# A change to a kernel

A Trainium2 kernel in raw Bass. Each change is traced through the code before it is run; then its result is given, and at the end why.

## The inputs

From the reference program:

~~~python
kernel_name = 'mk_adj_resnorm_d2_adj_r2_1db261'
~~~

The reference program's inputs, by name, type and shape:

~~~text
x: float32 [4096, 64]
adj: int32 [4096, 4096]
L0_gnn_W: float32 [64, 64]
L0_gnn_a: float32 [128, 1]
L1_gnn_Qw: float32 [64, 512]
L1_gnn_Qb: float32 [512]
L1_gnn_Kw: float32 [64, 512]
L1_gnn_Kb: float32 [512]
L1_gnn_Vw: float32 [64, 512]
L1_gnn_Vb: float32 [512]
L1_gnn_a: float32 [8, 1024, 8]
L1_gnn_Pw: float32 [512, 64]
L1_gnn_Pb: float32 [64]
~~~

## The kernel

This version passes the check below. Parts that the changes do not touch are left out, as marked.

~~~python
from contextlib import ExitStack
import concourse.bass as bass
from concourse import mybir
F32 = mybir.dt.float32
BF16 = mybir.dt.bfloat16
I8 = mybir.dt.int8
I32 = mybir.dt.int32
ALU = mybir.AluOpType
ACT = mybir.ActivationFunctionType
AX = mybir.AxisListType
P = 128
N = 4096
F = 64
NT = N // P
H = 8
TYPES = 8
KINDS = TYPES + 1
KH = KINDS * H
D1 = F * H
DC = D1 // P
# ... lines 21 to 24 left out
IB0 = 1024
IT0 = IB0 // P
UNIT = 512
UNITS = N // UNIT
HALF_J = 2
# ... lines 30 to 35 stand in the diff
HG = 4
GROUPS = H // HG
VISITS = NB1 * GROUPS
PAIRS = HG // 2
UNROLL = 4
# ... lines 41 to 43 left out
def gat_program(nc, x, xT, adj, w0, w0T, a12, qwT, qb, kwT, kb, vwT, vb, a_cat, pw, pb, out):
# ... lines 45 to 56 left out
    with ctx:
        def sb(name, shape, dt, stack=ctx):
            return stack.enter_context(nc.sbuf_tensor(name, shape, dt))
        def sem(name):
            return ctx.enter_context(nc.semaphore(name))
        g.sb, g.sem = sb, sem
        g.ident = sb("ident", [P, P], F32)
        g.ident_b = sb("ident_b", [P, P], BF16)
# ... lines 65 to 95 stand in the diff
    def __init__(self, eng, semaphore):
        self.eng, self.semaphore, self.count = eng, semaphore, 0
    def __call__(self, instruction):
        self.count += 1
        instruction.then_inc(self.semaphore, 1)
# ... lines 101 to 103 left out
def over_columns(ap, shape):
    return ap.unsqueeze(2).to_broadcast(shape)
def load_adj(sp, g, b, u):
    rows = g.adj[bass.ds(b * IB0, IB0), u * UNIT:(u + 1) * UNIT]
    sp.dma_start(g.raw[:, u % RAW, :, :], rows.rearrange("(t p) j -> p t j", p=P)).then_inc(g.raw_loaded[u % RAW], 16)
# ... lines 109 to 114 left out
def prepare(nc, g):
    sem = g.sem
    tau0, x0_w, r0_bc = g.tau0, g.x0_w, g.r0_bc
# ... lines 118 to 125 left out
    fold_in, pe_xsum, xsum_copied, pe_hsum = sem("fold_in"), sem("pe_xsum"), sem("xsum_copied"), sem("pe_hsum")
    NP = H // 2
    with ExitStack() as local:
# ... lines 129 to 133 left out
        f2_max = g.sb("f2_max", [P, 1], F32, local)
        beta1 = g.sb("beta1", [1, 1], F32, local)
        beta = g.sb("beta", [P, 1], F32, local)
        expo = g.sb("expo", [P, 3, NT], F32, local)
        r0 = g.sb("r0", [P, NT], F32, local)
# ... lines 139 to 144 stand in the diff
        vb_sb = g.sb("vb_sb", [F, H], F32, local)
        vb_bc = g.sb("vb_bc", [F, H, P], F32, local)
        pw_sb = g.sb("pw_sb", [F, H, F], F32, local)
        pb_sb = g.sb("pb_sb", [1, F], F32, local)
        xsum = g.sb("xsum", [F, P], F32, local)
        ps = [local.enter_context(nc.psum_tensor(f"prep_ps{i}", [P, BANK], F32)) for i in range(8)]
# ... lines 151 to 164 left out
        def _(sp):
            for dst, src in first_inputs:
                sp.dma_start(dst, src).then_inc(loaded, 16)
# ... lines 168 to 172 left out
            row = g.r0_dram.rearrange("t p -> (t p)").unsqueeze(0)
            sp.dma_start(r0_bc[:], row.to_broadcast([P, N])).then_inc(r_bcast, 16)
            sp.wait_ge(r_bcast, 16)
        @block.gpsimd
        def _(pool):
            pool.memset(g.ident[:], 0.0).then_inc(consts, 1)
# ... lines 179 to 185 left out
            for k in range(KINDS):
                code = k if k < TYPES else -1
                pool.memset(g.neg_kind[:, k:k + 1], float(-code)).then_inc(consts, 1)
        CONSTS = 6 + KINDS
        @block.scalar
        def _(act):
            with nc.allow_non_contiguous_dma(reason="biases of one column"):
                for dst, src in weights:
                    act.dma_start(dst, src).then_inc(w_loaded, 16)
            act.wait_ge(expo_ready, 1)
            nc.scalar.activation(r0[:], expo[:, 0, :], ACT.Exp).then_inc(exps_done, 1)
            nc.scalar.activation(tau0[:], expo[:, 1, :], ACT.Exp).then_inc(exps_done, 1)
            nc.scalar.activation(w_0[:], expo[:, 2, :], ACT.Exp).then_inc(exps_done, 1)
        @block.vector
        def _(dve):
# ... lines 201 to 204 left out
            nc.vector.tensor_copy(wa[:], ps[0][0:F, 0:2]).then_inc(wa_copied, 1)
            dve.wait_ge(pe_f, 1)
            step(nc.vector.tensor_copy(f12[:].rearrange("p t c -> p (t c)"), ps[1][:, 0:2 * NT]))
            nc.vector.tensor_reduce(f2_max[:], f12[:, :, 1], AX.X, ALU.max).then_inc(f_copied, 1)
            dve.wait_ge(pe_maxT, 1)
            nc.vector.tensor_reduce(beta1[:], ps[5][0:1, 0:P], AX.X, ALU.max).then_inc(max_row, 1)
# ... lines 211 to 215 left out
            nc.vector.tensor_scalar(expo[:, 1, :], expo[:, 2, :], -(1.0 - SLOPE0), None,
                                    ALU.mult).then_inc(expo_ready, 1)
            dve.wait_ge(pe_rT, 1)
            nc.vector.tensor_copy(r0T[:], ps[0][0:NT, 128:256]).then_inc(r_copied, 1)
            dve.wait_ge(exps_done, 3)
            dve.wait_ge(loaded, 16 * len(first_inputs))
            step(nc.vector.tensor_tensor(x0_w[:], g.x_sb[:], over_columns(w_0[:], [P, NT, F]), ALU.mult))
            step(nc.vector.tensor_copy(g.w0_rep[:], over_columns(w_0[:], [P, NT, 32])))
            dve.wait_ge(consts, CONSTS)
            step(nc.vector.tensor_reduce(g.den_rows[:], g.ident[:, 0:P:32], AX.X, ALU.add))
            dve.wait_ge(w_loaded, 16 * len(weights))
# ... lines 227 to 232 stand in the diff
            nc.vector.tensor_copy(xsum[:], ps[6][0:F, 0:P]).then_inc(xsum_copied, 1)
# ... lines 234 to 241 stand in the diff
                                           ps[3][rows, 0:NP * F].rearrange("p (q c) -> p q c", q=NP)))
                step(nc.vector.tensor_copy(
                    g.vp_fold[rows, :, 2 * F + s:2 * F + s + 1],
                    over_rows(g.ident[rows, (s + 1) * F - 1:(s + 1) * F], [F, NP, 1])))
            step(nc.vector.tensor_copy(g.out_bias[:], ps[4][:, 0:F]))
        @block.tensor
        def _(pe):
            pe.wait_ge(loaded, 16 * len(first_inputs))
            nc.tensor.matmul(ps[0][0:F, 0:2], w0T_sb[:], a12_sb[:], start=True, stop=True).then_inc(pe_wa, 1)
            pe.wait_ge(wa_copied, 1)
            for t in range(NT):
                last = nc.tensor.matmul(ps[1][:, 2 * t:2 * t + 2], xT_sb[:, t * P:(t + 1) * P], wa[:],
                                        start=True, stop=True)
            last.then_inc(pe_f, 1)
            pe.wait_ge(consts, CONSTS)
            pe.wait_ge(f_copied, 1)
            nc.tensor.transpose(ps[5][0:1, 0:P], f2_max[:], g.ident[:]).then_inc(pe_maxT, 1)
            pe.wait_ge(max_row, 1)
            nc.tensor.matmul(ps[5][:, P:P + 1], g.ones[0:1, :], beta1[:], start=True, stop=True).then_inc(pe_beta, 1)
            pe.wait_ge(exps_done, 1)
            nc.tensor.transpose(ps[0][0:NT, 128:256], r0[:], g.ident[:]).then_inc(pe_rT, 1)
            for t in range(NT):
                last = nc.tensor.matmul(ps[6][0:F, 0:P], g.x_sb[:, t, :], g.ones[:], start=(t == 0),
                                        stop=(t == NT - 1))
            last.then_inc(pe_xsum, 1)
# ... lines 267 to 277 stand in the diff
                                 start=True, stop=True)
            nc.tensor.matmul(ps[4][:, 0:F], g.ones[0:1, :], pb_sb[:], start=True, stop=False)
            for h in range(H):
                last = nc.tensor.matmul(ps[4][:, 0:F], vb_bc[:, h, :], pw_sb[:, h, :], start=False,
                                        stop=(h == H - 1))
            last.then_inc(pe_fold, 1)
def layer0(nc, g):
    sem = g.sem
    code_ready = sem("code_ready")
    squared = sem("squared")
    transposed = sem("transposed")
    dense_ready = sem("dense_ready")
    t_ready = sem("t0_ready")
# ... lines 291 to 312 stand in the diff
                for u in range(first, UNITS):
                    sp.wait_ge(code_ready, b * UNITS + (u + 1 - RAW))
                    load_adj(sp, g, b, u)
            load_block(0, RAW)
            with sp.Fori(1, NB0) as b:
                load_block(b, 0)
        @block.vector
        def _(dve):
            dve.sem_inc(t_ready, T_CREDIT)
            def clip(b, u):
                unit = b * UNITS + u
                dve.wait_ge(g.raw_loaded[u % RAW], b * (16 * UNITS // RAW) + 16 * (u // RAW + 1))
                dve.wait_ge(squared, unit + 1)
                dve.wait_ge(transposed, 2 * unit + 2)
                nc.vector.tensor_scalar(code[:, u % 2, :, :].rearrange("p t j -> p (t j)"),
                                        g.raw[:, u % RAW, :, :].rearrange("p t j -> p (t j)"),
# ... lines 329 to 347 stand in the diff
                            clip(b + 1, 0)
            clip(0, 0)
            with dve.Fori(0, NB0 - 1) as b:
                block_of_targets(b, False)
            block_of_targets(NB0 - 1, True)
        @block.scalar
        def _(act):
# ... lines 355 to 357 left out
            with act.Fori(0, NB0) as b:
                for u in range(UNITS):
                    unit = b * UNITS + u
                    for n in range(2):
                        half = unit * 2 + n
                        act.wait_ge(transposed, half + 1 + CREDIT)
                        act.wait_ge(codes_stored[n], 16 * unit + 16)
                        act.wait_ge(t_ready, half * HALF_J + HALF_J)
# ... lines 366 to 371 stand in the diff
                                                 accum_out=g.off_sum[:, bass.ds(unit, 1)]).then_inc(squared, 1)
                        act.wait_ge(codes_out, half + 1)
                        rows = (u * 2 + n) * HALF_J * P
                        dst = g.codes_dram[rows:rows + HALF_J * P, bass.ds(b * IB0, IB0)]
                        act.dma_start(dst.rearrange("(a p) i -> p a i", p=P),
# ... lines 377 to 389 stand in the diff
        def _(pe):
            pe.sem_inc(transposed, CREDIT)
            pe.sem_inc(multiplied, 2)
            def transpose(b, u, n):
                half = (b * UNITS + u) * 2 + n
                if n == 0:
# ... lines 396 to 401 stand in the diff
                        last = nc.tensor.transpose(tp[:, n, a, t * P:(t + 1) * P], code[:, u % 2, t, j:j + P],
                                                   g.ident_b[:])
                last.then_inc(transposed, 1)
# ... lines 405 to 411 stand in the diff
                    for a in range(HALF_J):
                        nc.tensor.matmul(u_ps[a * F:(a + 1) * F, 0, c:c + BANK], g.x0_w[:, jt + a, :],
                                         t0[:, n, a, c:c + BANK], start=(jt == 0), stop=(jt == NT - HALF_J))
                for c in range(0, IB0, BANK):
                    for a in range(HALF_J):
                        r = (jt + a) % 4 * 32
                        last = nc.tensor.matmul(u_ps[r:r + 32, 1, c:c + BANK], g.w0_rep[:, jt + a, :],
                                                t0[:, n, a, c:c + BANK], start=(jt < 4), stop=(jt >= NT - 4))
                last.then_inc(multiplied, 1)
            order = [(u, n) for u in range(UNITS) for n in range(2)]
            def block_of_targets(b, last_block):
                for m, (u, n) in enumerate(order):
                    if m + 1 < HALVES:
                        transpose(b, *order[m + 1])
# ... lines 426 to 439 stand in the diff
                block_of_targets(b, False)
            block_of_targets(NB0 - 1, True)
def between(nc, g):
    sem = g.sem
    dve_step, tables_step = sem("between_dve_step"), sem("tables_dve_step")
    elu_in, elu_exp = sem("elu_in"), sem("elu_exp")
    centered, squares, var_ready, root = sem("centered0"), sem("squares0"), sem("var0"), sem("root0")
    ones_set, one_copied = sem("ones_set"), sem("x1_one_copied")
    x1_ready, xT_made, xT_copied = sem("x1_ready"), sem("x1T_made"), sem("x1T_copied")
    s_made, s_copied = sem("s_made"), sem("s_copied")
# ... lines 450 to 456 stand in the diff
        z = g.sb("z", [P, NT], F32, local)
        den = g.sb("den", [P, NT], F32, local)
# ... lines 459 to 465 stand in the diff
        beta_d = g.sb("beta_d", [KH, KH], F32, local)
        beta_r = g.sb("beta_r", [P, KH], F32, local)
        e_r_all = g.sb("e_r", [P, NT * KH], F32, local)
# ... lines 469 to 479 stand in the diff
            def table(ap):
                return ap[:, 0:NT * wide].rearrange("p (t c) -> p t c", c=wide)
            s12 = s12_all[:, 0:NT * 2 * wide].rearrange("p (t s c) -> p t s c", s=2, c=wide)
            return wide, s12, table(e_r_all), table(e_t_all), table(e_c_all)
# ... lines 484 to 512 stand in the diff
            nc.vector.tensor_tensor(ha[:], ha[:], over_columns(z[:], [P, NT, F]), ALU.subtract).then_inc(centered, 1)
            dve.wait_ge(squares, 1)
            step(nc.vector.tensor_reduce(den[:], hb[:], AX.X, ALU.add))
            nc.vector.tensor_scalar(den[:], den[:], 1.0 / F, EPS, ALU.mult, ALU.add).then_inc(var_ready, 1)
# ... lines 517 to 526 stand in the diff
                wide, s12, e_r, e_t, e_c = tables(kinds)
                tiles, groups = score_groups(wide)
                for n in range(groups):
                    m = min(tiles, NT - n * tiles)
                    dve.wait_ge(s_made, n + 1)
                    nc.vector.tensor_copy(s12[:, n * tiles:n * tiles + m, :, :].rearrange("p t s c -> p (t s c)"),
                                          ps[n % BANKS][:, 0:m * 2 * wide]).then_inc(s_copied, 1)
                dve.wait_ge(s_copied, groups)
                nc.vector.tensor_reduce(b_max[:, 0:wide], s12[:, :, 1, :].rearrange("p t c -> p c t"), AX.X,
                                        ALU.max).then_inc(max_ready, 1)
                dve.wait_ge(max_made, 1)
                step(nc.vector.tensor_reduce(beta_col[0:wide, :], ps[7][0:wide, 0:P], AX.X, ALU.max))
                nc.vector.tensor_scalar(beta_d[0:wide, 0:wide], g.ident[0:wide, 0:wide], beta_col[0:wide, :], None,
                                        ALU.mult).then_inc(beta_diag, 1)
                dve.wait_ge(beta_made, 1)
                step(nc.vector.tensor_copy(beta_r[:, 0:wide], ps[7][:, P:P + wide]))
                shape = [P, NT, wide]
# ... lines 544 to 546 left out
                step(nc.vector.tensor_tensor(e_t, s12[:, :, 1, :], over_rows(beta_r[:, 0:wide], shape),
                                             ALU.subtract))
                nc.vector.tensor_scalar(e_t, e_t, -LIMIT, None, ALU.max).then_inc(expo_ready, 1)
                step(nc.vector.tensor_reduce(m_max[:], e_c.rearrange("p t (k h) -> p t h k", h=H), AX.X, ALU.max))
                for k in range(kinds):
                    cols = slice(k * H, (k + 1) * H)
# ... lines 553 to 568 stand in the diff
            nc.scalar.activation(rec[:], den[:], ACT.Sqrt).then_inc(root, 1)
            act.wait_ge(x1_ready, 1)
            nc.scalar.activation(x1_one[:, :, 0:F - 1], g.x1[:, :, 0:F - 1], ACT.Copy).then_inc(one_copied, 1)
            act.wait_ge(flag_row, 1)
            def program(kinds):
                wide, s12, e_r, e_t, e_c = tables(kinds)
                act.wait_ge(expo_ready, 1)
                nc.scalar.activation(g.tau[:, 0:NT * wide], e_t_all[:, 0:NT * wide], ACT.Exp,
                                     scale=-(1.0 - SLOPE1)).then_inc(exps_done, 1)
                nc.scalar.activation(g.w_exp[:, 0:NT * wide], e_t_all[:, 0:NT * wide], ACT.Exp).then_inc(exps_done, 1)
                act.wait_ge(expo_ready, 2)
                nc.scalar.activation(e_r, e_r, ACT.Exp).then_inc(exps_done, 1)
                nc.scalar.activation(e_c, e_c, ACT.Exp).then_inc(exps_done, 1)
            either(act, g, program)
# ... lines 583 to 637 stand in the diff
    codes_loaded = [sem(f"codes_loaded{n}") for n in range(UNROLL)]
    rows_loaded = [sem(f"rows_loaded{h}") for h in range(HG)]
    factors_loaded = sem("factors_loaded")
    kind_set = sem("kind_set")
# ... lines 642 to 644 left out
    t_ready = sem("t1_ready")
# ... lines 646 to 651 left out
    with ExitStack() as local:
        rows = g.sb("rows", [P, HG, IB1], F32, local)
        factors = g.sb("factors", [P, PAIRS, IB1], F32, local)
        u_sb = g.sb("u1_sb", [P, PAIRS, IB1], F32, local)
# ... lines 656 to 662 stand in the diff
        block = local.enter_context(nc.Block())
        def passes(eng, kinds, one_pass, peel_first=False):
            def visit(v, first):
                one_pass(v, 0, v * kinds, *first)
                if kinds > 2:
                    with eng.Fori(1, kinds - 1) as k:
# ... lines 669 to 678 left out
        def _(sp):
            sp.sem_inc(sums_stored, 16)
            def program(kinds):
                def load_codes(v, s, number):
                    b = v // GROUPS
                    for n in range(UNROLL):
                        sp.wait_ge(mask_ready, number * UNROLL + n + 1)
                        src = g.codes_dram[bass.ds((s * UNROLL + n) * P, P), bass.ds(b * IB1, IB1)]
                        sp.dma_start(codes[:, n, :], src).then_inc(codes_loaded[n], 16)
                def store_sums(p):
                    sp.wait_ge(weighed, p * PAIRS + PAIRS)
                    dst = g.acc_dram[bass.ds(p, 1), :, :, :].rearrange("v p q i -> (v p) (q i)")
                    sp.dma_start(dst, u_sb[:].rearrange("p q i -> p (q i)")).then_inc(sums_stored, 16)
                def one_pass(v, k, p, first=False):
                    b, group = v // GROUPS, v % GROUPS
                    for h in range(HG):
                        sp.wait_ge(t_ready, p * (NT * HG) + (T_CREDIT - HG + h + 1))
                        src = g.r_dram[bass.ds(k * H + group * HG + h, 1), bass.ds(b * IB1, IB1)]
                        sp.dma_start(rows[:, h, :], src.to_broadcast([P, IB1])).then_inc(rows_loaded[h], 16)
# ... lines 698 to 701 left out
                    for q in range(PAIRS):
                        for s in range(2):
                            src = g.c_dram[bass.ds(k * H + group * HG + (2 * q + s), 1), bass.ds(b * IB1, IB1)]
                            sp.dma_start(factors[s * F:(s + 1) * F, q, :],
                                         src.to_broadcast([F, IB1])).then_inc(factors_loaded, 16)
# ... lines 707 to 712 left out
                sp.wait_ge(sums_stored, 16 * (VISITS * kinds + 1))
                for n in range(UNROLL):
                    sp.wait_ge(codes_loaded[n], 16 * (VISITS * kinds * STEPS + 1))
            either(sp, g, program)
        @block.scalar
        def _(act):
            act.sem_inc(mask_ready, UNROLL)
            def program(kinds):
                wide = kinds * H
                def set_kind(k, number):
                    nc.scalar.activation(kind[:], g.neg_kind[:, bass.ds(k, 1)], ACT.Copy).then_inc(kind_set, 1)
                    act.wait_ge(kind_set, number + 1)
                def make_masks(v, k, s, number):
                    for n in range(UNROLL):
                        tile = number * UNROLL + n
                        act.wait_ge(pairs_done, tile * PAIRS + PAIRS)
                        act.wait_ge(t_ready, tile * HG + HG)
# ... lines 730 to 733 left out
                        for h in range(HG):
                            col = (s * UNROLL + n) * wide + k * H + (v % GROUPS) * HG + h
                            last = nc.scalar.activation(x_w[:, n, h, :], g.x1_one[:, bass.ds((s * UNROLL + n) * F, F)],
                                                        ACT.Copy, scale=g.w_exp[:, bass.ds(col, 1)])
                        last.then_inc(w_ready, 1)
                        act.wait_ge(mask_square, tile + 1)
                        nc.scalar.activation(mask[:, n, :], off_kind[:, n % 2, :], ACT.Relu, bias=1.0,
                                             scale=-1.0).then_inc(mask_ready, 1)
# ... lines 742 to 753 left out
        def _(dve):
            dve.sem_inc(t_ready, T_CREDIT)
            def program(kinds):
                wide = kinds * H
                def one_pass(v, k, p):
                    def step(s, first):
                        for n in range(UNROLL):
                            tile = p * NT + s * UNROLL + n
                            dve.wait_ge(mask_ready, tile + 1 + UNROLL)
                            for h in range(HG):
                                q = h // 2
                                if h % 2 == 0:
                                    dve.wait_ge(pairs_done, tile * PAIRS + (P_CREDIT - PAIRS + q + 1))
                                if first and n == 0:
                                    dve.wait_ge(rows_loaded[h], 16 * p + 16)
                                col = (s * UNROLL + n) * wide + k * H + (v % GROUPS) * HG + h
                                nc.vector.scalar_tensor_tensor(
                                    t1[:, q, h % 2, :], rows[:, h, :], g.tau[:, bass.ds(col, 1)], mask[:, n, :],
                                    ALU.max, ALU.mult).then_inc(t_ready, 1)
# ... lines 773 to 777 left out
                    for q in range(PAIRS):
                        dve.wait_ge(pairs_done, p * (NT * PAIRS) + (P_CREDIT + (NT - 1) * PAIRS + q + 1))
                        nc.vector.tensor_tensor(u_sb[:, q, :], u_ps[:, q, :], factors[:, q, :],
                                                ALU.mult).then_inc(weighed, 1)
# ... lines 782 to 784 left out
        def _(pe):
            pe.sem_inc(pairs_done, P_CREDIT)
            def program(kinds):
                def multiply(tile, p, n, first, last_tile):
                    pe.wait_ge(w_ready, tile + 1)
                    for q in range(PAIRS):
                        pe.wait_ge(t_ready, tile * HG + (T_CREDIT + 2 * q + 2))
                        if first and (not isinstance(p, int) or p >= 1):
                            pe.wait_ge(weighed, p * PAIRS - PAIRS + q + 1)
                        for c in range(0, IB1, BANK):
                            for s in range(2):
                                last = nc.tensor.matmul(u_ps[s * F:(s + 1) * F, q, c:c + BANK],
                                                        x_w[:, n, 2 * q + s, :], t1[:, q, s, c:c + BANK],
                                                        start=first, stop=last_tile)
                        last.then_inc(pairs_done, 1)
# ... lines 800 to 809 left out
def final(nc, g):
    sem = g.sem
# ... lines 812 to 817 left out
    ITC = 2
    CHUNKS = NT // ITC
    SLOTS = 2
    HP = H // 2
    WIDE = 256
    with ExitStack() as local:
        sums = g.sb("sums_in", [P, SLOTS, KINDS, HP, ITC * P], F32, local)
# ... lines 825 to 830 left out
        rec = g.sb("rec1", [P, NT], F32, local)
        ps = local.enter_context(nc.psum_tensor("fin_ps", [P, SLOTS, ITC * HP, WIDE], F32))
        block = local.enter_context(nc.Block())
        @block.sync
        def _(sp):
            def program(kinds):
                for c in range(CHUNKS):
# ... lines 838 to 840 left out
                    for group in range(GROUPS):
                        p = (b * GROUPS + group) * kinds
                        for q in range(PAIRS):
                            src = g.acc_dram[p:p + kinds, :, q, i:i + ITC * P].rearrange("k p i -> p k i")
                            sp.dma_start(sums[:, c % SLOTS, 0:kinds, group * PAIRS + q, :],
                                         src).then_inc(sums_loaded[c % SLOTS], 16)
# ... lines 847 to 851 left out
        def _(pe):
            def program(kinds):
                for c in range(CHUNKS):
# ... lines 855 to 858 left out
                    for t in range(ITC):
                        for q in range(HP):
                            for k in range(kinds):
                                last = nc.tensor.matmul(ps[:, n, t * HP + q, 0:2 * F + 2],
# ... lines 863 to 931 left out
~~~

## The check

Each version is built for the chip and then run in the instruction-level simulator with its race detector on. The run must end, and the outputs must be finite and agree with the reference within bounds. A version can fail by a data race, a semaphore race, a deadlock, NaN or inf, wrong values, a read of memory that it has not written, or a refusal by the build. The simulator fills memory that was never written with NaN and refuses most reads of bytes that still belong to an earlier tile.

## Change 1, to the kernel above

~~~diff
--- before.py
+++ after.py
@@ -30,6 +30,8 @@
 HALVES = 2 * UNITS
 NB0 = N // IB0
 RAW = 4
+CAPPED = (1, 0)
+CAP = 2.0 ** 120
 BANK = 512
 IB1 = 2048
 NB1 = N // IB1
@@ -65,31 +67,30 @@
         g.ones = sb("ones", [P, P], F32)
         g.neg_kind = sb("neg_kind", [P, KINDS], F32)
         g.minus_half = sb("minus_half", [P, 1], F32)
-        g.g_fold = sb("g_fold", [F + 1, 2 * KH], F32)
+        g.g_fold = sb("g_fold", [P, 2 * KH], F32)
         g.vp_fold = sb("vp_fold", [P, H // 2, 2 * F + 2], F32)
         g.out_bias = sb("out_bias", [P, F], F32)
+        g.general = sb("general", [1, 1], I32)
+        g.x_sb = sb("x_sb", [P, NT, F], F32)
+        g.u_all = sb("u0_all", [P, 2, N], F32)
+        g.w0_twice = sb("w0_twice", [P, F], F32)
+        g.den_rows = sb("den_rows", [P, 1], F32)
+        g.hsum = sb("hsum", [P, F], F32)
+        g.off_sum = sb("off_sum", [P, NB0 * UNITS], F32)
+        with ExitStack() as first:
+            g.tau0 = sb("tau0", [P, NT], F32, first)
+            g.x0_w = sb("x0_w", [P, NT, F], F32, first)
+            g.w0_rep = sb("w0_rep", [P, NT, 32], F32, first)
+            g.r0_bc = sb("r0_bc", [P, N], F32, first)
+            g.raw = sb("raw", [P, RAW, IT0, UNIT], I32, first)
+            g.raw_loaded = [sem(f"raw_loaded{n}") for n in range(RAW)]
+            prepare(nc, g)
+            layer0(nc, g)
         g.x1 = sb("x1", [P, NT, F], F32)
         g.x1_one = sb("x1_one", [P, NT * F], F32)
         g.tau = sb("tau", [P, NT * KH], F32)
         g.w_exp = sb("w_exp", [P, NT * KH], F32)
-        g.general = sb("general", [1, 1], I32)
-        with ExitStack() as early:
-            g.x_sb = sb("x_sb", [P, NT, F], F32, early)
-            g.num0 = sb("num0", [P, NT, F + 1], F32, early)
-            g.hsum = sb("hsum", [P, F], F32, early)
-            g.off_sum = sb("off_sum", [P, NB0 * UNITS], F32, early)
-            with ExitStack() as first:
-                g.w0_twice = sb("w0_twice", [P, F], F32, first)
-                g.den_rows = sb("den_rows", [P, 1], F32, first)
-                g.tau0 = sb("tau0", [P, NT], F32, first)
-                g.x0_w = sb("x0_w", [P, NT, F], F32, first)
-                g.w0_rep = sb("w0_rep", [P, NT, 32], F32, first)
-                g.r0_bc = sb("r0_bc", [P, N], F32, first)
-                g.raw = sb("raw", [P, RAW, IT0, UNIT], I32, first)
-                g.raw_loaded = [sem(f"raw_loaded{n}") for n in range(RAW)]
-                prepare(nc, g)
-                layer0(nc, g)
-            between(nc, g)
+        between(nc, g)
         layer1(nc, g)
         final(nc, g)
 class Chain:
@@ -139,6 +140,7 @@
         w_0 = g.sb("w_0", [P, NT], F32, local)
         r0T = g.sb("r0T", [NT, P], F32, local)
         qk = g.sb("qk", [P, 2, DC, F + 1], F32, local)
+        qk_d = g.sb("qk_d", [P, 2 * DC, P], F32, local)
         a_sb = g.sb("a_sb", [P, 2 * DC, TYPES * H], F32, local)
         vwT_sb = g.sb("vwT_sb", [F, H, F], F32, local)
         vwT_d = g.sb("vwT_d", [F, H, F], F32, local)
@@ -227,6 +229,14 @@
             for h in range(H):
                 nc.vector.tensor_scalar(vwT_d[:, h, :], vwT_sb[:, h, :], vwT_sb[:, h, F - 1:F], None,
                                         ALU.subtract).then_inc(fold_in, 1)
+            qk_m = qk[:].rearrange("p s d c -> p (s d) c")
+            for s in range(2):
+                cols = slice(s * F, (s + 1) * F - 1)
+                nc.vector.tensor_tensor(qk_d[:, :, cols], qk_m[:, :, 0:F - 1],
+                                        qk_m[:, :, F - 1:F].to_broadcast([P, 2 * DC, F - 1]),
+                                        ALU.subtract).then_inc(fold_in, 1)
+                nc.vector.tensor_copy(qk_d[:, :, (s + 1) * F - 1:(s + 1) * F],
+                                      qk_m[:, :, F:F + 1]).then_inc(fold_in, 1)
             nc.vector.tensor_tensor(vb_bc[:], over_columns(vb_sb[:], [F, H, P]),
                                     over_rows(g.ones[0:F, :], [F, H, P]), ALU.mult).then_inc(fold_in, 1)
             dve.wait_ge(pe_xsum, 1)
@@ -234,8 +244,8 @@
             dve.wait_ge(pe_hsum, 1)
             step(nc.vector.tensor_copy(g.hsum[:], ps[7][:, 0:F]))
             dve.wait_ge(pe_fold, 1)
-            step(nc.vector.tensor_copy(g.g_fold[:, 0:TYPES * H], ps[2][0:F + 1, 0:TYPES * H]))
-            step(nc.vector.tensor_copy(g.g_fold[:, KH:KH + TYPES * H], ps[2][0:F + 1, TYPES * H:2 * TYPES * H]))
+            step(nc.vector.tensor_copy(g.g_fold[:, 0:TYPES * H], ps[2][:, 0:TYPES * H]))
+            step(nc.vector.tensor_copy(g.g_fold[:, KH:KH + TYPES * H], ps[2][:, TYPES * H:2 * TYPES * H]))
             for s in range(2):
                 rows = slice(s * F, (s + 1) * F)
                 step(nc.vector.tensor_copy(g.vp_fold[rows, :, s * F:(s + 1) * F],
@@ -267,11 +277,11 @@
             pe.wait_ge(xsum_copied, 1)
             nc.tensor.matmul(ps[7][:, 0:F], xsum[:], g.w0_twice[0:F, :], start=True, stop=True).then_inc(pe_hsum, 1)
             pe.wait_ge(w_loaded, 16 * len(weights))
+            pe.wait_ge(fold_in, H + 5)
             for s in range(2):
                 for d in range(DC):
-                    nc.tensor.matmul(ps[2][0:F + 1, s * TYPES * H:(s + 1) * TYPES * H], qk[:, s, d, :],
+                    nc.tensor.matmul(ps[2][:, s * TYPES * H:(s + 1) * TYPES * H], qk_d[:, s * DC + d, :],
                                      a_sb[:, s * DC + d, :], start=(d == 0), stop=(d == DC - 1))
-            pe.wait_ge(fold_in, H + 1)
             for h in range(H):
                 rows = slice((h % 2) * F, (h % 2 + 1) * F)
                 nc.tensor.matmul(ps[3][rows, (h // 2) * F:(h // 2 + 1) * F], vwT_d[:, h, :], pw_sb[:, h, :],
@@ -291,22 +301,21 @@
     multiplied = sem("multiplied")
     codes_out = sem("codes_out")
     codes_stored = [sem(f"codes_stored{n}") for n in range(2)]
+    cap_ready = sem("cap_ready")
     u_copied = sem("u_copied")
-    num_ready, num_copied = sem("num_ready"), sem("num_copied")
     CREDIT = 4
     T_CREDIT = 2 * HALF_J
+    DENSE = 2 * HALF_J - sum(CAPPED)
     with ExitStack() as local:
         code = g.sb("code", [P, 2, IT0, UNIT], BF16, local)
         junk = g.sb("junk", [P, IT0 * UNIT], BF16, local)
         dense = g.sb("dense", [P, HALF_J, IB0], F32, local)
         t0 = g.sb("t0", [P, 2, HALF_J, IB0], F32, local)
         code_t = g.sb("code_t", [P, 2, HALF_J, IB0], I8, local)
-        u_sb = g.sb("u_sb", [P, 2, IB0], F32, local)
+        cap = g.sb("cap", [P, IB0], BF16, local)
         tp = local.enter_context(nc.psum_tensor("tp", [P, 2, HALF_J, IB0], BF16))
         u_ps = local.enter_context(nc.psum_tensor("u_ps", [P, 2, IB0], F32))
         block = local.enter_context(nc.Block())
-        NTB = IT0 // 2
-        n_ps = [u_ps[:, 1, n * BANK:n * BANK + NTB * (F + 1)] for n in range(2)]
         @block.sync
         def _(sp):
             def load_block(b, first):
@@ -329,19 +338,27 @@
                                         float(TYPES - 1), -1.0, ALU.min, ALU.max).then_inc(code_ready, 1)
             def block_of_targets(b, last_block):
                 for u in range(UNITS):
+                    unit = b * UNITS + u
                     for n in range(2):
                         half = (b * UNITS + u) * 2 + n
-                        for a in range(HALF_J):
+                        row = g.r0_bc[:, bass.ds(b * IB0, IB0)]
+                        by_code = HALF_J - CAPPED[n]
+                        for a in range(by_code):
                             jt = (u * 2 + n) * HALF_J + a
                             dve.wait_ge(t_ready, half * HALF_J + (T_CREDIT - HALF_J + a + 1))
-                            nc.vector.tensor_scalar(dense[:, a, :], g.r0_bc[:, bass.ds(b * IB0, IB0)],
-                                                    g.tau0[:, jt:jt + 1], None, ALU.max).then_inc(dense_ready, 1)
+                            nc.vector.tensor_scalar(dense[:, a, :], row, g.tau0[:, jt:jt + 1], None,
+                                                    ALU.max).then_inc(dense_ready, 1)
                         dve.wait_ge(codes_out, half + 1)
                         dve.wait_ge(multiplied, half + 1)
-                        for a in range(HALF_J):
-                            dve.wait_ge(dense_ready, half * HALF_J + a + 1)
+                        for a in range(by_code):
+                            dve.wait_ge(dense_ready, unit * DENSE + n * (HALF_J - CAPPED[0]) + a + 1)
                             nc.vector.scalar_tensor_tensor(t0[:, n, a, :], code_t[:, n, a, :], 0.0, dense[:, a, :],
                                                            ALU.is_gt, ALU.mult).then_inc(t_ready, 1)
+                        if CAPPED[n]:
+                            jt = (u * 2 + n) * HALF_J + by_code
+                            dve.wait_ge(cap_ready, unit + 1)
+                            nc.vector.scalar_tensor_tensor(t0[:, n, by_code, :], row, g.tau0[:, jt:jt + 1], cap[:],
+                                                           ALU.max, ALU.min).then_inc(t_ready, 1)
                         if n == 0 and u + 1 < UNITS:
                             clip(b, u + 1)
                         elif n == 0 and not last_block:
@@ -366,6 +383,9 @@
                         nc.scalar.activation(code_t[:, n, :, :].rearrange("p a i -> p (a i)"),
                                              tp[:, n, :, :].rearrange("p a i -> p (a i)"),
                                              ACT.Copy).then_inc(codes_out, 1)
+                        if CAPPED[n]:
+                            nc.scalar.activation(cap[:], tp[:, n, HALF_J - 1, :], ACT.Relu,
+                                                 scale=CAP).then_inc(cap_ready, 1)
                         if n == 1:
                             nc.scalar.activation(junk[:], code[:, u % 2, :, :].rearrange("p t j -> p (t j)"),
                                                  ACT.Square, bias=g.minus_half[:],
@@ -377,13 +397,8 @@
                                       code_t[:, n, :, :]).then_inc(codes_stored[n], 16)
                 act.wait_ge(multiplied, b * HALVES + HALVES + 2)
                 for s in range(2):
-                    nc.scalar.activation(u_sb[:, s, :], u_ps[:, s, :], ACT.Copy).then_inc(u_copied, 1)
-                act.wait_ge(num_ready, b + 1)
-                for n in range(2):
-                    nc.scalar.activation(
-                        g.num0[:].rearrange("p t c -> p (t c)")[
-                            :, bass.ds(b * (IT0 * (F + 1)) + n * NTB * (F + 1), NTB * (F + 1))],
-                        n_ps[n], ACT.Copy).then_inc(num_copied, 1)
+                    nc.scalar.activation(g.u_all[:, s, bass.ds(b * IB0, IB0)], u_ps[:, s, :],
+                                         ACT.Copy).then_inc(u_copied, 1)
             for n in range(2):
                 act.wait_ge(codes_stored[n], 16 * (NB0 * UNITS + 1))
         @block.tensor
@@ -396,6 +411,8 @@
                     pe.wait_ge(code_ready, b * UNITS + u + 1)
                 if not isinstance(half, int) or half >= 2:
                     pe.wait_ge(codes_out, half - 1)
+                    if CAPPED[n]:
+                        pe.wait_ge(cap_ready, b * UNITS + u)
                 for a in range(HALF_J):
                     for t in range(IT0):
                         j = (n * HALF_J + a) * P
@@ -405,7 +422,7 @@
             def multiply(b, u, n):
                 half = (b * UNITS + u) * 2 + n
                 if u == 0 and n == 0 and (not isinstance(b, int) or b >= 1):
-                    pe.wait_ge(num_copied, 2 * b)
+                    pe.wait_ge(u_copied, 2 * b)
                 pe.wait_ge(t_ready, half * HALF_J + (T_CREDIT + HALF_J))
                 jt = (u * 2 + n) * HALF_J
                 for c in range(0, IB0, BANK):
@@ -426,14 +443,6 @@
                     elif not last_block:
                         transpose(b + 1, 0, 0)
                     multiply(b, u, n)
-                pe.wait_ge(u_copied, 2 * b + 2)
-                for t in range(IT0):
-                    n, c = t // NTB, t % NTB * (F + 1)
-                    nc.tensor.matmul(n_ps[n][:, c:c + F], u_sb[:, 0, t * P:(t + 1) * P], g.w0_twice[:],
-                                     start=True, stop=True)
-                    last = nc.tensor.matmul(n_ps[n][:, c + F:c + F + 1], u_sb[:, 1, t * P:(t + 1) * P],
-                                            g.den_rows[:], start=True, stop=True)
-                last.then_inc(num_ready, 1)
             transpose(0, 0, 0)
             block_of_targets(0, False)
             with pe.Fori(1, NB0 - 1) as b:
@@ -450,7 +459,7 @@
     max_ready, max_made, beta_diag, beta_made = sem("b_max"), sem("b_maxT"), sem("beta_diag"), sem("beta_made")
     expo_ready, exps_done = sem("expo1_ready"), sem("exps1_done")
     rows_made, rows_copied, rows_stored = sem("rows_made"), sem("rows_copied"), sem("rows_stored")
-    flag_max, flag_T, flag_row = sem("flag_max"), sem("flag_T"), sem("flag_row")
+    flag_max, flag_row, num_made = sem("flag_max"), sem("flag_row"), sem("num_made")
     TG = BANK // P
     BANKS = 7
     with ExitStack() as local:
@@ -459,7 +468,7 @@
         rec = g.sb("rec", [P, NT], F32, local)
         ha = g.sb("ha", [P, NT, F], F32, local)
         hb = g.sb("hb", [P, NT, F], F32, local)
-        x1T = g.sb("x1T", [F + 1, N], F32, local)
+        x1T = g.sb("x1T", [P, N // 2], F32, local)
         s12_all = g.sb("s12", [P, NT * 2 * KH], F32, local)
         b_max = g.sb("b_max", [P, KH], F32, local)
         beta_col = g.sb("beta_col", [KH, 1], F32, local)
@@ -469,11 +478,16 @@
         e_t_all = g.sb("e_t", [P, NT * KH], F32, local)
         e_c_all = g.sb("e_c", [P, NT * KH], F32, local)
         m_max = g.sb("m_max", [P, NT, H], F32, local)
-        rowsT = g.sb("rowsT", [KH, 2, N], F32, local)
+        rowsT = g.sb("rowsT", [P, 2, N], F32, local)
         off_max = g.sb("off_max", [P, 1], F32, local)
         off_row = g.sb("off_row", [1, 1], F32, local)
-        ps = [local.enter_context(nc.psum_tensor(f"mid_ps{i}", [P, BANK], F32)) for i in range(8)]
+        ps_all = local.enter_context(nc.psum_tensor("mid_ps", [P, 8, BANK], F32))
+        ps = [ps_all[:, i, :] for i in range(8)]
+        NTB = NT // 8
+        num0 = ps_all[:, :, 0:NTB * (F + 1)].rearrange("p n (t c) -> p n t c", c=F + 1)
         block = local.enter_context(nc.Block())
+        def by_bank(ap):
+            return ap.rearrange("p (n t) c -> p n t c", t=NTB)
         x1_one = g.x1_one[:].rearrange("p (t c) -> p t c", c=F)
         def tables(kinds):
             wide = kinds * H
@@ -484,29 +498,32 @@
         def score_groups(wide):
             tiles = min(BANK // (2 * wide), 8)
             return tiles, -(-NT // tiles)
+        def row_groups(wide):
+            tiles = 8 if 8 * wide <= P else 1
+            return tiles, NT // (tiles * TG)
         @block.gpsimd
         def _(pool):
-            pool.memset(x1T[F:F + 1, :], 1.0).then_inc(ones_set, 1)
-            pool.wait_ge(ones_set, 1)
             pool.memset(x1_one[:, :, F - 1:F], 1.0).then_inc(ones_set, 1)
         @block.vector
         def _(dve):
             step = Chain(dve, dve_step)
             nc.vector.tensor_reduce(off_max[:], g.off_sum[:], AX.X, ALU.max).then_inc(flag_max, 1)
-            step(nc.vector.tensor_scalar(z[:], g.num0[:, :, F], 0.0, None, ALU.is_equal))
-            step(nc.vector.scalar_tensor_tensor(den[:], z[:], float(N), g.num0[:, :, F], ALU.mult, ALU.add))
+            dve.wait_ge(num_made, 1)
+            zb, db = (a[:].rearrange("p (n t) -> p n t", t=NTB) for a in (z, den))
+            step(nc.vector.tensor_scalar(zb, num0[:, :, :, F], 0.0, None, ALU.is_equal))
+            step(nc.vector.scalar_tensor_tensor(db, zb, float(N), num0[:, :, :, F], ALU.mult, ALU.add))
             step(nc.vector.reciprocal(rec[:], den[:]))
             step(nc.vector.tensor_tensor(ha[:], over_rows(g.hsum[:], [P, NT, F]), over_columns(z[:], [P, NT, F]),
                                          ALU.mult))
-            step(nc.vector.tensor_tensor(ha[:], ha[:], g.num0[:, :, 0:F], ALU.add))
-            step(nc.vector.tensor_tensor(ha[:], ha[:], over_columns(rec[:], [P, NT, F]), ALU.mult))
-            nc.vector.tensor_scalar(hb[:], ha[:], 0.0, None, ALU.min).then_inc(elu_in, 1)
-            dve.wait_ge(flag_T, 1)
-            step(nc.vector.tensor_reduce(off_row[:], ps[7][0:1, 0:P], AX.X, ALU.max))
+            step(nc.vector.tensor_tensor(by_bank(ha[:]), by_bank(ha[:]), num0[:, :, :, 0:F], ALU.add))
+            nc.vector.tensor_tensor(ha[:], ha[:], over_columns(rec[:], [P, NT, F]), ALU.mult).then_inc(elu_in, 1)
+            dve.wait_ge(elu_in, 1)
+            step(nc.vector.tensor_reduce(off_row[:], ps[7][0:1, BANK - P:BANK], AX.X, ALU.max))
             quiet = float(IT0 * UNIT) / 4.0
             nc.vector.tensor_scalar(g.general[:], off_row[:], quiet, None, ALU.is_gt).then_inc(flag_row, 1)
+            dve.wait_ge(elu_exp, 1)
             step(nc.vector.scalar_tensor_tensor(ha[:], ha[:], 0.0, g.x_sb[:], ALU.max, ALU.add))
-            dve.wait_ge(elu_exp, 1)
+            dve.wait_ge(elu_exp, 2)
             step(nc.vector.scalar_tensor_tensor(ha[:], hb[:], -1.0, ha[:], ALU.add, ALU.add))
             step(nc.vector.tensor_reduce(z[:], ha[:], AX.X, ALU.add))
             step(nc.vector.tensor_scalar(z[:], z[:], 1.0 / F, None, ALU.mult))
@@ -517,10 +534,9 @@
             dve.wait_ge(root, 1)
             step(nc.vector.reciprocal(rec[:], rec[:]))
             nc.vector.tensor_tensor(g.x1[:], ha[:], over_columns(rec[:], [P, NT, F]), ALU.mult).then_inc(x1_ready, 1)
-            for n in range(NT // TG):
+            for n in range(NT // 2 // TG):
                 dve.wait_ge(xT_made, n + 1)
-                nc.vector.tensor_copy(x1T[0:F, n * TG * P:(n + 1) * TG * P],
-                                      ps[n % BANKS][0:F, :]).then_inc(xT_copied, 1)
+                nc.vector.tensor_copy(x1T[:, n * BANK:(n + 1) * BANK], ps[n]).then_inc(xT_copied, 1)
             dve.wait_ge(flag_row, 1)
             def program(kinds):
                 step = Chain(dve, tables_step)
@@ -553,16 +569,19 @@
                     step(nc.vector.tensor_tensor(e_c[:, :, cols], e_c[:, :, cols], m_max[:], ALU.subtract))
                 step(nc.vector.tensor_scalar(s12[:, :, 0, :], e_r, 0.0, None, ALU.max))
                 nc.vector.tensor_tensor(e_c, e_c, s12[:, :, 0, :], ALU.subtract).then_inc(expo_ready, 1)
-                for n in range(2 * NT // TG):
-                    s, m = divmod(n, NT // TG)
+                tiles, groups = row_groups(wide)
+                for n in range(2 * groups):
+                    s, m = divmod(n, groups)
                     dve.wait_ge(rows_made, n + 1)
-                    nc.vector.tensor_copy(rowsT[0:wide, s, m * TG * P:(m + 1) * TG * P],
-                                          ps[n % BANKS][0:wide, :]).then_inc(rows_copied, 1)
+                    nc.vector.tensor_copy(rowsT[0:tiles * wide, s, m * BANK:(m + 1) * BANK],
+                                          ps[n % BANKS][0:tiles * wide, :]).then_inc(rows_copied, 1)
             either(dve, g, program)
         @block.scalar
         def _(act):
             act.wait_ge(elu_in, 1)
-            nc.scalar.activation(hb[:], hb[:], ACT.Exp).then_inc(elu_exp, 1)
+            nc.scalar.activation(hb[:], ha[:], ACT.Relu, scale=-1.0).then_inc(elu_exp, 1)
+            act.wait_ge(elu_exp, 1)
+            nc.scalar.activation(hb[:], hb[:], ACT.Exp, scale=-1.0).then_inc(elu_exp, 1)
             act.wait_ge(centered, 1)
             nc.scalar.activation(hb[:], ha[:], ACT.Square).then_inc(squares, 1)
             act.wait_ge(var_ready, 1)
@@ -583,55 +602,69 @@
         @block.tensor
         def _(pe):
             pe.wait_ge(flag_max, 1)
-            nc.tensor.transpose(ps[7][0:1, 0:P], off_max[:], g.ident[:]).then_inc(flag_T, 1)
-            pe.wait_ge(x1_ready, 1)
-            for n in range(NT // TG):
-                if n >= BANKS:
-                    pe.wait_ge(xT_copied, n - BANKS + 1)
+            nc.tensor.transpose(ps[7][0:1, BANK - P:BANK], off_max[:], g.ident[:])
+            for t in range(NT):
+                nc.tensor.matmul(num0[:, t // NTB, t % NTB, 0:F], g.u_all[:, 0, t * P:(t + 1) * P], g.w0_twice[:],
+                                 start=True, stop=True)
+                last = nc.tensor.matmul(num0[:, t // NTB, t % NTB, F:F + 1], g.u_all[:, 1, t * P:(t + 1) * P],
+                                        g.den_rows[:], start=True, stop=True)
+            last.then_inc(num_made, 1)
+            pe.wait_ge(one_copied, 1)
+            pe.wait_ge(ones_set, 1)
+            for n in range(NT // 2 // TG):
                 for t in range(TG):
-                    last = nc.tensor.transpose(ps[n % BANKS][0:F, t * P:(t + 1) * P], g.x1[:, n * TG + t, :],
-                                               g.ident[:])
+                    pair = n * TG + t
+                    last = nc.tensor.transpose(ps[n][:, t * P:(t + 1) * P],
+                                               g.x1_one[:, pair * 2 * F:(pair + 1) * 2 * F], g.ident[:])
                 last.then_inc(xT_made, 1)
-            pe.wait_ge(ones_set, 2)
             pe.wait_ge(flag_row, 1)
             def program(kinds):
                 wide, s12, e_r, e_t, e_c = tables(kinds)
                 tiles, groups = score_groups(wide)
                 folded = g.g_fold[:].rearrange("c (s k) -> c s k", s=2)[:, :, 0:wide]
-                pe.wait_ge(xT_copied, NT // TG)
+                pe.wait_ge(xT_copied, NT // 2 // TG)
                 for n in range(groups):
                     m = min(tiles, NT - n * tiles)
                     if n >= BANKS:
                         pe.wait_ge(s_copied, n - BANKS + 1)
                     for t in range(m):
                         it = n * tiles + t
+                        half = slice(it % 2 * F, (it % 2 + 1) * F)
                         last = nc.tensor.matmul(ps[n % BANKS][:, t * 2 * wide:(t + 1) * 2 * wide],
-                                                x1T[:, it * P:(it + 1) * P], folded, start=True, stop=True)
+                                                x1T[half, it // 2 * P:(it // 2 + 1) * P], folded[half, :, :],
+                                                start=True, stop=True)
                     last.then_inc(s_made, 1)
                 pe.wait_ge(max_ready, 1)
                 nc.tensor.transpose(ps[7][0:wide, 0:P], b_max[:, 0:wide], g.ident[:]).then_inc(max_made, 1)
                 pe.wait_ge(beta_diag, 1)
                 nc.tensor.matmul(ps[7][:, P:P + wide], g.ones[0:wide, :], beta_d[0:wide, 0:wide], start=True,
                                  stop=True).then_inc(beta_made, 1)
-                for n in range(2 * NT // TG):
-                    s, m = divmod(n, NT // TG)
+                tiles, groups = row_groups(wide)
+                for n in range(2 * groups):
+                    s, m = divmod(n, groups)
                     if m == 0:
                         pe.wait_ge(exps_done, 3 + s)
                     if n >= BANKS:
                         pe.wait_ge(rows_copied, n - BANKS + 1)
                     for t in range(TG):
-                        last = nc.tensor.transpose(ps[n % BANKS][0:wide, t * P:(t + 1) * P],
-                                                   (e_r, e_c)[s][:, m * TG + t, :], g.ident[:])
+                        c = (m * TG + t) * tiles * wide
+                        last = nc.tensor.transpose(ps[n % BANKS][0:tiles * wide, t * P:(t + 1) * P],
+                                                   (e_r_all, e_c_all)[s][:, c:c + tiles * wide], g.ident[:])
                     last.then_inc(rows_made, 1)
             either(pe, g, program)
         @block.sync
         def _(sp):
             sp.wait_ge(flag_row, 1)
             def program(kinds):
+                wide = kinds * H
+                tiles, groups = row_groups(wide)
                 for s, dst in enumerate((g.r_dram, g.c_dram)):
-                    sp.wait_ge(rows_copied, (s + 1) * (NT // TG))
-                    sp.dma_start(dst[0:kinds * H, :], rowsT[0:kinds * H, s, :]).then_inc(rows_stored, 16)
-                sp.wait_ge(rows_stored, 32)
+                    sp.wait_ge(rows_copied, (s + 1) * groups)
+                    by_tile = dst[0:wide, :].rearrange("k (m t i) -> t k m i", t=tiles, i=P)
+                    for t in range(tiles):
+                        src = rowsT[t * wide:(t + 1) * wide, s, 0:groups * BANK].rearrange("k (m i) -> k m i", i=P)
+                        sp.dma_start(by_tile[t], src).then_inc(rows_stored, 16)
+                sp.wait_ge(rows_stored, 2 * tiles * 16)
             either(sp, g, program)
 def layer1(nc, g):
     sem = g.sem
@@ -656,7 +689,7 @@
         t1 = g.sb("t1", [P, PAIRS, 2, IB1], F32, local)
         mask = g.sb("mask", [P, UNROLL, IB1], BF16, local)
         kind = g.sb("kind", [P, 1], F32, local)
-        off_kind = g.sb("off_kind", [P, 2, IB1], BF16, local)
+        off_kind = g.sb("off_kind", [P, 2, IB1], I8, local)
         codes = g.sb("codes", [P, UNROLL, IB1], I8, local)
         x_w = g.sb("x_w", [P, UNROLL, HG, F], F32, local)
         u_ps = local.enter_context(nc.psum_tensor("u1_ps", [P, PAIRS, IB1], F32))
~~~

### Trace

1. Hunks in order.
- `CAPPED = (1, 0)`, `CAP = 2.0 ** 120`.
- `g_fold` grows to [P, 144]; `num0` leaves SBUF; `u_all` [P, 2, N] is added; `x1`, `x1_one`, `tau`, `w_exp` are allocated after `layer0`.
- `prepare`: `qk_d`, four more `fold_in` increments, a full-partition `ps[2]`, and the wait `H + 5`.
- `layer0`: `cap`, `cap_ready`, `DENSE`; `u_sb`, `n_ps`, `num_ready`, `num_copied` go; PE waits on `u_copied`.
- `between`: `num_made`, one `ps_all`, `num0` in PSUM, `flag_T` removed, ELU through Relu and Exp on ScalarE, paired transposes of `x1_one`, score matmuls on partition halves, `row_groups`, split row stores.
- `layer1`: `off_kind` becomes I8.

2. SBUF per partition.
- Persistent: `u_all` 32 KiB, `x_sb` 8, the rest about 3.5, so 43.5 KiB.
- `layer0`: `x0_w` 8, `w0_rep` 4, `r0_bc` 16, `raw` 4·8·512·4 = 64, so 92. Locals: `code` 16, `junk` 8, `dense` 8, `t0` 16, `code_t` 4, `cap` 2, so 54. Total about 190 KiB, under 208.
- `between`: 43.5 + 34 (`x1` 8, `x1_one` 8, `tau` 9, `w_exp` 9) + `ha`, `hb` 16 + `x1T` 8 + `s12` 18 + three tables 27 + `rowsT` 32 + about 2.5 = 181 KiB.
- `layer1`: 77.5 + `rows` 32 + `factors` 16 + `u_sb` 16 + `t1` 32 + `mask` 16 + `off_kind` 4 + `codes` 8 + `x_w` 4 = 205.5 before rounding, close enough to need bytes.

3. `layer1` in bytes. `ident` 512, `ident_b` 256, `ones` 512, `neg_kind` 36, `minus_half` 4, `g_fold` 576, `vp_fold` 2080, `out_bias` 256, `general` 4, `x_sb` 8192, `u_all` 32768, `w0_twice` 256, `den_rows` 4, `hsum` 256, `off_sum` 128 sum to 45840, so the small tensors are 4.8 KiB, not 3.5; step 2's totals rise by 1.3 KiB. Add 34816 and locals 131076: 211732 bytes. About 212,800 bytes are usable, leaving about 1,100 bytes for padding. It fits. The line that writes `off_kind` is left out; the squared code differences are integers up to 81 or less, which int8 holds. The tensors of `final` are mostly left out.

4. `prepare`. DVE increments `fold_in` 8 + 4 + 1 = 13 = `H + 5`, so PE waits for all. `qk_d` columns 0..62, 63, 64..126, 127 are all written. Columns 63 and 127 carry the bias and the others subtract weight column 63, valid as `x1` sums to zero per row. The reads follow `dve.wait_ge(w_loaded, ...)`; the list `weights` is left out.

5. `layer0` counts. Each half gives 2 `t_ready` (n = 0: 1 + 1), unchanged. `dense_ready` gives 3 per unit; the wait is 3·unit + 1 for n = 0 and 3·unit + 2, + 3 for n = 1, which matches. Rewriting `dense[:, 1]` at half h waits `t_ready >= 2h + 4`, covering its read at half h − 2.

6. `cap`. ScalarE writes it at half h after `act.wait_ge(t_ready, half * HALF_J + HALF_J)`, which with credit 4 covers all of half h − 2, the last reader. DVE reads after `cap_ready >= unit + 1`. PE rewrites `tp[:, 0]` after `cap_ready >= unit`, the previous unit's read; at half 2 that is 1, posted without needing half 2. A code of 1..7 times 2^120 is finite in bf16, and `min` gives the dense value or 0.

7. The end of a block. PE restarts `u_ps` after `u_copied >= 2b`, both copies of block b − 1. `b * IB0` reaches 3072 + 1024 = N.

8. `num0`. NTB = 4 gives 260 columns per bank; the flag transpose sits in columns 384..511 of bank 7. `start=True` clears bits, not data, per the Trainium skill, PSUM — Partial Sum Buffer. `num_made` rides the last matmul, and matmuls complete in order, so it replaces `flag_T`. Later PE writes wait `one_copied`, which follows `x1_ready` and therefore all stepped reads of `num0` and `off_row`.

9. ELU. Relu reads `ha` after `elu_in`; DVE overwrites `ha` after `elu_exp >= 1` and reads `hb` after 2. `dve.wait_ge(elu_in, 1)` orders its own write. exp(−relu(−x)) equals exp(min(x, 0)).

10. Paired transposes. n = 0..3, pairs 0..15, inputs [128, 128], banks 0..3, copied into `x1T` columns 0..2047. `x1_one` column 63 comes from the memset, waited by `ones_set >= 1`. Scores wait `xT_copied >= 4`.

11. Score matmuls. The operands are `x1T[half, ...]` and `folded[half, :, :]`, with `half` = 0:64 for even `it` and 64:128 for odd `it`. K is 64, and the start partition of the operands sets the row tile, so even tiles use rows 0..63 and odd tiles rows 64..127. Do two row tiles write one bank? The output is `ps[n % BANKS][:, t * 2 * wide:(t + 1) * 2 * wide]`, all 128 partitions, one bank for the whole group. The values passed as `kinds` are left out. For kinds = 9, wide = 72 and tiles = 512 // 144 = 3: group 0 runs it = 0, 1, 2 on row tiles 0, 64, 0 into bank 0, columns 0, 144, 288. For wide 8 or 16, tiles = 8, alternating in one bank. Every kinds from 1 to 9 gives at least 3 tiles.

12. What separates them? The inner loop holds no wait, and only `last` increments. The Trainium skill, TensorE: Matmul & The Clock Gate, states that matmuls start and end in program order but run concurrently on distinct row groups; that order gives no separation in time. The Trainium skill, PSUM — Partial Sum Buffer, states that different row tiles may not access one bank at once, that software must synchronise them, and that disjoint columns still collide. The old form used `x1T[:, ...]` from partition 0 throughout. The alternating outputs in `layer0` are column tiles on disjoint partitions, the allowed case. So it = 0 and it = 1 write the same bank and quadrants unordered: a bank conflict, in either branch.

13. Row stores. With tiles = 8, groups = 32 // 32 = 1; transpose t covers source tiles 8t..8t+7, partition = tile·wide + k. The destination index (m·8 + t)·128 + i, m = 0..3, matches `src`. With tiles = 1, groups = 8, the old layout. `rows_stored` totals 2·tiles·16. Writes to `ps[0]` follow `exps_done`, after the score copies.

14. Weighing. Counts, layouts and values close. Space in `layer1` fits by about 1,100 bytes, so a build refusal is possible only through padding and would come first, but the printed sizes do not show it. The row-tile conflict of steps 11 and 12 holds on every schedule, in the first score group. The forecast is a PSUM bank conflict.

Verdict before the run: it fails with a data race (chance of passing: 33 in 100).

### Result

The version failed with a data race.

~~~text
PsumBankConflict: PSUM bank conflict (core 0): PE WRITE(mid_ps) and the earlier PE WRITE(mid_ps) both use PSUM bank 0, partitions 0-31, and nothing orders them: the earlier instruction is PE instruction #1712 and engine PE is only synchronized with PE instructions through #1711. PSUM collision: two Tensor Engine matmuls from different row tiles (stationary operands at SBUF partitions 0 and 64, tiling mode 64x128) write the same PSUM bank quadrant (partitions 0-127 and 0-127) without ordering. The PE array runs different row tiles of one tiling mode concurrently; on trn2 this is NRT error 1004 (PSUM_COLLISION) at 4 or more fp32 columns per matmul and silently wrong sums at 1-2 columns.
Prior Instruction I-3288 :  PE Matmult wait:S[x1T_copied]>=4 out=[dt.float32@mid_ps_set:[[4096, 128], [1, 32]]] in=[dt.float32@g_fold_set:[[144, 64], [72, 2], [1, 16]], dt.float32@x1T_set:[[2048, 64], [1, 128]]] start_tensor_calc=True stop_tensor_calc=True tile_size=(64, 128) tile_position=(0, 0) 
Current Instruction I-3289 :  PE Matmult out=[dt.float32@mid_ps_set+32:[[4096, 128], [1, 32]]] in=[dt.float32@g_fold_set+9216:[[144, 64], [72, 2], [1, 16]], dt.float32@x1T_set+131072:[[2048, 64], [1, 128]]] start_tensor_calc=True stop_tensor_calc=True tile_size=(64, 128) tile_position=(64, 0) 
~~~

## Trying a fix

Steps 11 and 12 found it: I-3288 and I-3289 are tiles 0 and 1 of group 0, at row tiles 0 and 64, both in `mid_ps` bank 0. Giving each group tiles of one parity keeps one row tile per bank until `s_copied` orders its reuse.

~~~diff
--- before.py
+++ after.py
@@ -498,5 +498,5 @@
         def score_groups(wide):
             tiles = min(BANK // (2 * wide), 8)
-            return tiles, -(-NT // tiles)
+            return tiles, 2 * -(-NT // (2 * tiles))
         def row_groups(wide):
             tiles = 8 if 8 * wide <= P else 1
@@ -544,8 +544,11 @@
                 tiles, groups = score_groups(wide)
                 for n in range(groups):
-                    m = min(tiles, NT - n * tiles)
+                    start = n // 2 * tiles
+                    m = min(tiles, NT // 2 - start)
                     dve.wait_ge(s_made, n + 1)
-                    nc.vector.tensor_copy(s12[:, n * tiles:n * tiles + m, :, :].rearrange("p t s c -> p (t s c)"),
-                                          ps[n % BANKS][:, 0:m * 2 * wide]).then_inc(s_copied, 1)
+                    by_parity = s12.rearrange("p (t e) s c -> p e t (s c)", e=2)
+                    nc.vector.tensor_copy(by_parity[:, n % 2, start:start + m, :],
+                                          ps[n % BANKS][:, 0:m * 2 * wide].rearrange(
+                                              "p (t c) -> p t c", c=2 * wide)).then_inc(s_copied, 1)
                 dve.wait_ge(s_copied, groups)
                 nc.vector.tensor_reduce(b_max[:, 0:wide], s12[:, :, 1, :].rearrange("p t c -> p c t"), AX.X,
@@ -625,9 +628,10 @@
                 pe.wait_ge(xT_copied, NT // 2 // TG)
                 for n in range(groups):
-                    m = min(tiles, NT - n * tiles)
+                    start = n // 2 * tiles
+                    m = min(tiles, NT // 2 - start)
                     if n >= BANKS:
                         pe.wait_ge(s_copied, n - BANKS + 1)
                     for t in range(m):
-                        it = n * tiles + t
+                        it = 2 * (start + t) + n % 2
                         half = slice(it % 2 * F, (it % 2 + 1) * F)
                         last = nc.tensor.matmul(ps[n % BANKS][:, t * 2 * wide:(t + 1) * 2 * wide],
~~~

Bank 0 takes even tiles in group 0 and bank 1 odd tiles in group 1. For nine kinds there are 12 groups; group 7 reuses bank 0 at row tile 64, but only after `s_copied` counts group 0. Both engines use the same counts, and the copy interleaves parities into the old `s12` layout. No space is added. The remaining risks are the four-dimensional rearrangement and a later fault in the row stores or final values. Chance of passing: 84 in 100.

The patched version passed the check.

The patched version passed, which bears out the conflict and the parity grouping; it was not run on a chip. The patch cures the fault: each group keeps one row tile, and a bank changes row tile only behind the existing `s_copied` wait. It adds no wait line and keeps the paired transposes. At nine kinds it makes 12 groups instead of 11, a case that no run shown names.

## Why change 1 failed

The deciding rule is the one cited in step 12 from the Trainium skill, PSUM — Partial Sum Buffer: different row tiles may not access one bank at the same time, and software must order them. The message puts error 1004 at 4 or more fp32 columns, and these matmuls write 32, so the fault is real on the chip. The inner loop had no wait before the change either; one row tile throughout protected it.

The trace in hindsight. The forecast was right: steps 11 and 12 decided it, by the real cause. Step 2's "the rest about 3.5" was false: the small tensors are 4880 bytes, 4.8 KiB, as step 3 corrected. Step 3's int8 claim guessed at the left-out writer of `off_kind`; codes −1..7 give at most 64. Step 4 rested on the left-out `weights`, and step 11 on the left-out values of `kinds`. The failing version built and ran as far as the conflict, which settles the doubt over the margin of about 1,100 bytes. The patched version leaves the other changed lines alone and passes, so the simulator finds no fault there. No run shown reports the conflict at `wide` = 72.

To carry over. When a change slices a matmul's operands by partition, so that matmuls with no wait between them use different row tiles, list the PSUM bank and quadrants each one writes. Where both would write one quadrant of one bank in one tiling mode, they need different banks or quadrants, one row tile, or a semaphore wait or an explicit drain between them; program order and disjoint columns do not separate them.
